# A change to a kernel

A Trainium2 kernel in Tile. Each change is traced through the code before it is run; then its result is given, and at the end why.

## The inputs

From the reference program:

~~~python
kernel_name = 'mk_macaron_d4_jaxref_r8_82cc13'
~~~

The reference program's inputs, by name, type and shape:

~~~text
L0_attn_x: float32 [2, 512, 256]
L0_attn_q_w: float32 [256, 256]
L0_attn_k_w: float32 [256, 256]
L0_attn_v_w: float32 [256, 256]
L0_attn_g_w: float32 [256, 256]
L0_attn_out_w: float32 [256, 256]
L0_attn_fc1_w: float32 [256, 1024]
L0_attn_fc1_b: float32 [1024]
L0_attn_fc2_w: float32 [1024, 256]
L0_attn_fc2_b: float32 [256]
L0_attn_retn_norm_w: float32 [256]
L0_attn_final_norm_w: float32 [256]
L0_ffn_wg_router: float32 [32, 256]
L0_ffn_w_gate: float32 [32, 256, 176]
L0_ffn_w_up: float32 [32, 256, 176]
L0_ffn_w_down: float32 [32, 176, 256]
L0_ffn_ws_gate: float32 [256, 352]
L0_ffn_ws_up: float32 [256, 352]
L0_ffn_ws_down: float32 [352, 256]
L1_attn_Wq: float32 [256, 256]
L1_attn_bq: float32 [256]
L1_attn_Wk: float32 [256, 256]
L1_attn_bk: float32 [256]
L1_attn_Wv: float32 [256, 256]
L1_attn_bv: float32 [256]
L1_attn_Wo: float32 [256, 256]
L1_attn_bo: float32 [256]
L1_attn_Wi: float32 [256, 1]
L1_attn_bi: float32 [1]
L1_ffn_weight: float32 [256, 256]
L1_ffn_bias: float32 [256]
L2_attn_W_in: float32 [256, 1288]
L2_attn_conv_w: float32 [768, 4]
L2_attn_conv_b: float32 [768]
L2_attn_dt_bias: float32 [8]
L2_attn_A_log: float32 [8]
L2_attn_D_param: float32 [8]
L2_attn_norm_w: float32 [512]
L2_attn_W_out: float32 [512, 256]
L2_ffn_wg: float32 [256, 8]
L2_ffn_W: float32 [8, 256, 256]
L2_ffn_b: float32 [8, 256]
L3_attn_in_proj_w: float32 [256, 8512]
L3_attn_conv_w: float32 [4352, 4]
L3_attn_conv_b: float32 [4352]
L3_attn_dt_bias: float32 [64]
L3_attn_A_log: float32 [64]
L3_attn_D_param: float32 [64]
L3_attn_norm_w: float32 [4096]
L3_attn_out_proj_w: float32 [4096, 256]
L3_ffn_gate_w: float32 [8, 256]
L3_ffn_w1: float32 [8, 256, 176]
L3_ffn_w2: float32 [8, 176, 256]
L3_ffn_w3: float32 [8, 256, 176]
L3_ffn_sw1: float32 [256, 176]
L3_ffn_sw2: float32 [176, 256]
L3_ffn_sw3: float32 [256, 176]
~~~

## The kernel

This version passes the check below. Parts that the changes do not touch are left out, as marked.

~~~python
from contextlib import ExitStack, contextmanager, nullcontext
from functools import partial
from itertools import groupby
import numpy as np
import concourse.bass as bass
import concourse.tile as tile
from concourse import mybir
F32 = mybir.dt.float32
AF = mybir.ActivationFunctionType
ALU = mybir.AluOpType
AX = mybir.AxisListType
I32 = mybir.dt.int32
PSUM = bass.MemoryType.PSUM
DRAM = bass.MemoryType.DRAM
P = 128
B, S, D = 2, 512, 256
T = B * S
NC = T // P
CB = S // P
KD = D // P
EPS = 1e-5
NH, DH = 16, 16
WCOLS = 3072
_CST = {}
def _const_array():
    p = np.arange(P)[:, None]
    f = np.arange(P)[None, :]
    parts = {
        "ident": (p == f),
        "le": np.concatenate([p <= f, np.ones((P, S - P), bool)], 1),
        "gt": (p > f),
        "lt": (p < f),
        "hm": (p // DH == np.arange(8)[None, :]),
# ... lines 34 to 41 stand in the diff
        v = np.asarray(v, np.float32)
        _CST[k] = (at, v.shape[1])
        at += v.shape[1]
        out.append(v)
    return np.ascontiguousarray(np.concatenate(out, 1))
def _retention_tables():
    angle = (1.0 / 10000.0 ** np.linspace(0.0, 1.0, DH // 2)).astype(np.float32)
    ang = (np.arange(S, dtype=np.float32)[:, None] * np.repeat(angle, 2)[None, :]).astype(np.float64)
    sin, cos = np.sin(ang), np.cos(ang)
    sign = np.where(np.arange(DH) % 2 == 0, -1.0, 1.0)
    i = np.arange(S, dtype=np.float64)[:, None]
    decay = np.log(1.0 - 2.0 ** (-5.0 - np.arange(NH, dtype=np.float64)))[None, :]
    norm = np.sqrt(np.cumsum(np.exp(i * decay), 0))
    qf = np.exp(i * decay) / norm
    kf = np.exp(-i * decay) * DH**-0.5
    tabs = []
    for base in (cos, sin * sign):
        rows = [(base[:, None, :] * g[:, :, None]).reshape(S, D) for g in (qf, kf)]
        tabs.append(np.concatenate(rows, 1))
    t = np.stack(tabs, 1).reshape(CB, P, 2, 2 * D).transpose(1, 0, 2, 3)
    return np.ascontiguousarray(t.reshape(P, -1), np.float32)
_const_array()
class Net:
    def __init__(self, ctx, tc, a, out):
        self.ctx, self.tc, self.nc, self.a, self.out = ctx, tc, tc.nc, a, out
        self.keep = ctx.enter_context(tc.tile_pool(name="keep", bufs=1))
        self.wpool = ctx.enter_context(tc.tile_pool(name="weights", bufs=5))
        self.dram = ctx.enter_context(tc.tile_pool(name="hbm", bufs=1, space=DRAM))
        self.turn, self.calls = 0, 0
        self.pending = {}
        self.ahead = None
        nc = self.nc
        self.x = self.keep.tile([P, NC, D], F32, name="x")
        nc.sync.dma_start(
            self.x.rearrange("p (b c) d -> p b c d", b=B),
# ... lines 77 to 82 left out
        self.ident = self.c["ident"]
        self.ones = self.c["le"][:, P : 2 * P]
        self.eps = self.keep.tile([P, 1], F32, name="eps")
        nc.vector.memset(self.eps, EPS)
        self.mhalf = self.keep.tile([P, CB], F32, name="mhalf")
        nc.vector.memset(self.mhalf, -0.5)
    def w(self, name):
        return self.wpool.tile([P, WCOLS], F32, tag="w", name=name)
    def row(self, name, n=D, pool=None):
# ... lines 92 to 104 left out
    @contextmanager
    def in_order(self, tail, engines=("PE", "Activation", "DVE", "Pool")):
        traced = self.nc.cur_bb.bb.instructions
        last = traced[-1]
        yield
        start = next(k for k in reversed(range(len(traced))) if traced[k] is last) + 1
        for i in traced[start:]:
            e = i.engine.name
            if e in engines:
                if e in tail:
                    self.tc.add_manual_dep(
                        i,
                        tail[e].name,
                        mybir.DependencyInfo(mybir.DependencyClass.NoSync, mybir.DependencyReason.DATA),
                        reason="in_order",
                    )
                tail[e] = i
# ... lines 122 to 127 left out
    def prepare_next(self):
        if self.ahead:
            ahead, self.ahead = self.ahead, None
            ahead()
    def transpose_tokens(self, src, dst, psum, half):
        for k in range(KD):
            ps = psum.tile([P, S], F32, tag="mm", name="ps_tr")
            for j in range(CB):
                self.nc.tensor.transpose(
                    ps[:, j * P : (j + 1) * P], src[:, j, k * P : (k + 1) * P], self.ident
                )
            self.evac(dst[:, k, half * S : (half + 1) * S], ps)
# ... lines 140 to 148 left out
    def layernorm(self, pool, xn, b):
        nc = self.nc
        mv = self.moments(pool, b)
        rstd = pool.tile([P, CB], F32, name=f"ln_rstd{b}")
        nc.gpsimd.tensor_scalar(rstd, mv[:, :, 1], EPS, None, ALU.add)
        nc.gpsimd.tensor_tensor(rstd, rstd, self.mhalf, ALU.pow)
        for cc in range(CB):
            c = b * CB + cc
            nc.vector.tensor_scalar(
                xn[:, cc, :], self.x[:, c, :], mv[:, cc, 0:1], rstd[:, cc : cc + 1], ALU.subtract, ALU.mult
            )
    def layernorm_T(self, es, psum):
        xT = es.enter_context(self.tc.tile_pool(name="xT", bufs=1)).tile([P, KD, T], F32, name="xT")
        p = es.enter_context(self.tc.tile_pool(name="ln", bufs=1))
        def row(b):
            xn = p.tile([P, CB, D], F32, tag="xn", name="xn")
            self.layernorm(p, xn, b)
            self.transpose_tokens(xn, xT, psum, b)
        return xT, row
    def rms(self, pool, out, h, w):
# ... lines 169 to 171 left out
        nc.vector.tensor_reduce(r, out, AX.X, ALU.add)
# ... lines 173 to 175 left out
    def topk(self, pool, s, e, k):
# ... lines 177 to 184 left out
        thr = m8[:, :, k - 1 : k].to_broadcast([P, NC, e])
        nc.vector.tensor_tensor(gt, s, thr, ALU.is_gt)
        nc.vector.tensor_tensor(eq, s, thr, ALU.is_equal)
        nc.vector.tensor_reduce(need, gt, AX.X, ALU.add)
        nc.vector.tensor_scalar(need, need, -1.0, float(k), ALU.mult, ALU.add)
        for c in range(NC):
            nc.vector.tensor_tensor_scan(cum[:, c, :], self.ones[:, :e], eq[:, c, :], 0.0, ALU.mult, ALU.add)
        nc.vector.tensor_tensor(cum, cum, need.unsqueeze(2).to_broadcast([P, NC, e]), ALU.is_le)
# ... lines 193 to 195 left out
    def logits(self, pool, psum, xT, wT, e):
        lg = pool.tile([P, NC, e], F32, name="lg")
        ps = psum.tile([P, NC, e], F32, tag="mm", name="ps_lg")
        for c in range(NC):
            for k in range(KD):
                self.nc.tensor.matmul(
                    ps[:, c, :], xT[:, k, c * P : (c + 1) * P], wT[:, k, :], start=(k == 0), stop=(k == KD - 1)
                )
        self.nc.vector.tensor_copy(lg, ps)
        return lg
    def router_weights(self, pool, psum, hbm, e):
        nc = self.nc
        w = pool.tile([e, D], F32, name="router")
        nc.sync.dma_start(w, hbm)
        wT = pool.tile([P, KD, e], F32, name="routerT")
        ps = psum.tile([P, KD, e], F32, tag="mm", name="ps_rt")
        for k in range(KD):
            nc.tensor.transpose(ps[:, k, :], w[:, k * P : (k + 1) * P], self.ident[:e, :e])
        nc.vector.tensor_copy(wT, ps)
        return wT
# ... lines 216 to 228 left out
    def shared_unit(self, work, psA, psM, xT, blocks, half, scale):
        nc = self.nc
        cols = slice(half * S, (half + 1) * S)
        acc = [psA.tile([P, 2, D], F32, tag="acc", name=f"acc{i}") for i in range(2)]
        def front(gv, uv, bw):
            pg = psM.tile([P, S], F32, tag="mm", name="pg")
            pu = psM.tile([P, S], F32, tag="mm", name="pu")
            for ps, wv in ((pg, gv), (pu, uv)):
                for k in range(KD):
                    nc.tensor.matmul(ps[:bw], wv[:, k, :], xT[:, k, cols], start=(k == 0), stop=(k == KD - 1))
            s = work.tile([P, S], F32, tag="s", name="s")
            h = work.tile([P, S], F32, tag="h", name="h")
            nc.scalar.activation(s[:bw], pg[:bw], AF.Silu)
            nc.vector.scalar_tensor_tensor(h[:bw], s[:bw], scale, pu[:bw], ALU.mult, ALU.mult)
            return h
        def back(h, dv, bw, first, last):
            for tc_ in range(CB):
                nc.tensor.matmul(
                    acc[tc_ // 2][:, tc_ % 2, :],
                    h[:bw, tc_ * P : (tc_ + 1) * P],
                    dv,
                    start=first and tc_ % 2 == 0,
                    stop=last,
                    skip_group_check=True,
                )
        pending = None
        for n, (gv, uv, dv, bw) in enumerate(blocks):
            h = front(gv, uv, bw)
            if pending is not None:
                back(*pending)
            pending = (h, dv, bw, n == 0, n == len(blocks) - 1)
        back(*pending)
        for i in range(2):
            c0 = half * CB + 2 * i
            nc.vector.tensor_tensor(self.x[:, c0 : c0 + 2, :], self.x[:, c0 : c0 + 2, :], acc[i], ALU.add)
    def comb_transposed(self, pool, psum, comb, groups):
        ct = pool.tile([8, groups, T], F32, name="combT")
        for g in range(groups):
            for half in range(B):
                ps = psum.tile([8, S], F32, tag="mm", name="ps_ct")
                for j in range(CB):
                    self.nc.tensor.transpose(
                        ps[:, j * P : (j + 1) * P], comb[:, half * CB + j, g * 8 : (g + 1) * 8], self.ident
                    )
                self.evac(ct[:, g, half * S : (half + 1) * S], ps)
# ... lines 274 to 284 stand in the diff
            nc.vector.tensor_tensor(pre[:, c + 1, :], pre[:, c, :], mask[:, c, :], ALU.add)
        pos = psM.tile([P, NC + 1, e], F32, tag="mm", name="ps_pos")
        nc.tensor.matmul(pos, self.ones, pre, start=True, stop=False, skip_group_check=True)
        nc.tensor.matmul(pos[:, :NC, :], self.c["lt"], mask, start=False, stop=True, skip_group_check=True)
        first = tp.tile([P, NC], F32, name="sl_first")
        nc.vector.tensor_scalar(first, self.c["icol"], float(r), float(r - 1), ALU.mult, ALU.add)
        row = tp.tile([P, NC, e], F32, name="sl_row")
        for c in range(NC):
            nc.vector.tensor_tensor_scan(row[:, c, :], self.ones[:, :e], mask[:, c, :], 0.0, ALU.mult, ALU.add)
        nc.vector.tensor_tensor(row, row, first.unsqueeze(2).to_broadcast([P, NC, e]), ALU.add)
        full = sb.tile([P, 1], F32, name="sl_full")
        nc.vector.tensor_reduce(full, pos[:, NC, :], AX.X, ALU.max)
        keep = tp.tile([P, NC, e], F32, name="sl_keep")
        nc.vector.scalar_tensor_tensor(keep, pos[:, :NC, :], float(cap), mask, ALU.is_lt, ALU.mult)
        v = tp.tile([P, NC, e], F32, name="sl_v")
        nc.vector.scalar_tensor_tensor(v, pos[:, :NC, :], -4096.0, keep, ALU.add, ALU.mult)
        vi = tp.tile([P, 3, NC * e], I32, name="sl_vi")
        vf = v.rearrange("p c e -> p (c e)")
        nc.vector.tensor_scalar(vi[:, 0, :], vf, 4096.0, None, ALU.add)
        nc.vector.tensor_scalar(vi[:, 1, :], vi[:, 0, :], 5, None, ALU.logical_shift_right)
# ... lines 305 to 338 stand in the diff
        nc.vector.tensor_scalar(tf, pt, 0.0, 65536.0, ALU.is_equal, ALU.mult)
        nc.vector.scalar_tensor_tensor(put, pt, -float(r), tf, ALU.add, ALU.add)
        nc.vector.tensor_scalar(get, put, r.bit_length() - 1, None, ALU.logical_shift_right)
        return get, put, full
    def experts_sparse(self, ew, ps, xes, table, rows, lists, w, ex, f, tiles, per):
        nc = self.nc
        get, put = lists
        FH = f // 2
        g, up, down = w
        last = rows.shape[0] - 1
        def load(e):
            t = self.w("we")
            wgu = t[:, : 2 * KD * f].rearrange("p (n k f) -> p n k f", k=KD, n=2)
            wd = t[:FH, 2 * KD * f : 2 * KD * f + 2 * D].rearrange("p (q d) -> p q d", q=2)
            nc.sync.dma_start(wgu[:, 0], g[e].rearrange("(p k) f -> p k f", k=KD))
            nc.sync.dma_start(wgu[:, 1], up[e].rearrange("(p k) f -> p k f", k=KD))
            nc.sync.dma_start(wd, down[e].rearrange("(p q) d -> p q d", q=2))
            return wgu, wd
        def gather(n, e, js):
            xe = xes[n % len(xes)]
            for i, j in enumerate(js):
                nc.gpsimd.indirect_dma_start(
                    xe[:, i, :],
                    None,
                    table,
                    bass.IndirectOffsetOnAxis(get[:, e * per + j : e * per + j + 1], 0),
# ... lines 365 to 367 left out
            return xe
        def turn_x(n, xe, nt):
            pt = ps.tile([P, KD, nt * P], F32, name="ps_xe")
            for k in range(KD):
                for i in range(nt):
                    nc.tensor.transpose(pt[:, k, i * P : (i + 1) * P], xe[:, i, k:D:KD], self.ident)
            xeT = ew.tile([P, KD, nt * P], F32, name=f"xeT{n % 2}")
            self.evac(xeT, pt)
            return xeT
        def hidden(n, e, xe, xeT, wgu, nt):
            h = ew.tile([P, nt, f], F32, name=f"he{n % 2}")
            for i in range(nt):
# ... lines 380 to 384 left out
                s = ew.tile([P, f], F32, name=f"se{i}")
                nc.scalar.activation(s, pg[:, 0, :], AF.Silu)
                nc.vector.scalar_tensor_tensor(
                    h[:, i, :], s, xe[:, i, D + e : D + e + 1], pg[:, 1, :], ALU.mult, ALU.mult
                )
            return h
        def turn_h(n, h, nt):
            pt = ps.tile([FH, 2, nt * P], F32, name="ps_he")
            for q in range(2):
                for i in range(nt):
                    nc.tensor.transpose(pt[:, q, i * P : (i + 1) * P], h[:, i, q::2], self.ident)
            hT = ew.tile([FH, 2, nt * P], F32, name=f"hT{n % 2}")
            self.evac(hT, pt)
            return hT
        def down_(n, e, js, hT, wd):
            nt = len(js)
            y = ew.tile([P, nt, D], F32, name=f"ye{n % 4}")
            py = ps.tile([P, nt, D], F32, name=f"ps_ye{n % 2}")
            for i in range(nt):
# ... lines 404 to 408 left out
            for i, j in enumerate(js):
                put_rows = nc.gpsimd.indirect_dma_start(
                    rows,
                    bass.IndirectOffsetOnAxis(put[:, e * per + j : e * per + j + 1], 0),
                    y[:, i, :],
                    None,
                    bounds_check=last,
                    oob_is_err=False,
                )
                for other in self.puts:
                    self.tc.declare_no_dep(put_rows.ins, other.ins, reason="no two slots have one row")
                self.puts.append(put_rows)
        AHEAD = 4
        units = [(e, tiles[i : i + 2]) for e in ex for i in range(0, len(tiles), 2)]
        N = len(units)
        st, held = {}, {}
        def fetch(n):
            e, js = units[n]
            if e not in held:
                held[e] = load(e)
            st[n] = [held[e], gather(n, e, js)]
        for n in range(min(AHEAD, N)):
            fetch(n)
        for n in range(N + 2):
            if n + AHEAD < N:
                fetch(n + AHEAD)
            if n < N:
                st[n].append(turn_x(n, st[n][1], len(units[n][1])))
            if 0 <= n - 2 < N:
                st[n - 2].append(turn_h(n - 2, st[n - 2][3], len(units[n - 2][1])))
            if 0 <= n - 1 < N:
                (wgu, _), xe, xeT = st[n - 1][:3]
                e, js = units[n - 1]
                st[n - 1].append(hidden(n - 1, e, xe, xeT, wgu, len(js)))
            if 0 <= n - 2 < N:
                down_(n - 2, *units[n - 2], st[n - 2][4], st[n - 2][0][1])
                del st[n - 2]
    def moe(self, pre, names, E, F, K, FS, PER, tiles, cap, r, scores, scale):
        nc, tc, a = self.nc, self.tc, self.a
        router, wg, wu, wd, sg, su, sd = (a[pre + n] for n in names)
        RW = D + E
# ... lines 450 to 460 stand in the diff
                psA = fs.enter_context(tc.tile_pool(name="f0a", bufs=2, space=PSUM))
                psM = fs.enter_context(tc.tile_pool(name="f0m", bufs=4, space=PSUM))
                psL = fs.enter_context(tc.tile_pool(name="f0l", bufs=2, space=PSUM))
                xT = fs.enter_context(tc.tile_pool(name="xT", bufs=1)).tile([P, KD, T], F32, name="xT")
                work = fs.enter_context(tc.tile_pool(name="f0w", bufs=2))
# ... lines 466 to 478 stand in the diff
                    for c in range(NC):
                        nc.gpsimd.dma_start(rv[c, :, :K, :], zero.unsqueeze(1).to_broadcast([P, K, D]))
                m = sb.tile([P, NC], F32, name="m")
                scores(s, m)
                mask = self.topk(sb, s, E, K)
                get, put, full = self.slot_lists(lists, sb, psL, mask, E, PER * P, cap, r)
                nc.vector.tensor_tensor(s, s, mask, ALU.mult)
                nc.vector.tensor_reduce(m, s, AX.X, ALU.add)
                nc.vector.tensor_scalar(m, m, 1e-20, None, ALU.add)
                nc.vector.reciprocal(m, m)
                nc.vector.tensor_scalar(m, m, scale, None, ALU.mult)
# ... lines 490 to 507 stand in the diff
                for i in range(2):
                    nc.sync.dma_start(y2[:, i], rv[c0 + i, :, :K, :])
                for i in range(2):
                    y, xc, n = y2[:, i], self.x[:, c0 + i, :], K
                    if n == 6:
                        nc.vector.tensor_tensor(y[:, 0:3], y[:, 0:3], y[:, 3:6], ALU.add)
# ... lines 514 to 516 left out
        for b in range(B):
            self.pending[b] = partial(add_rows, b)
    def l0_ffn(self):
        nc = self.nc
        E, K = 32, 6
        def softmax(s, m):
            mb = m.unsqueeze(2).to_broadcast([P, NC, E])
            nc.vector.tensor_reduce(m, s, AX.X, ALU.max)
            nc.vector.tensor_tensor(s, s, mb, ALU.subtract)
            nc.scalar.activation(s, s, AF.Exp)
            nc.vector.tensor_reduce(m, s, AX.X, ALU.add)
# ... lines 528 to 530 left out
        self.moe("L0_ffn_", names, E, 176, K, 352, 4, [0, 1], 2 * (T * K // E), 8, softmax, 0.5)
    @contextmanager
    def l3_weights(self):
        self.mixer_constants("L3_attn_", 64)
        yield
    def l3_ffn(self):
        def sigmoid(s, m):
# ... lines 538 to 543 stand in the diff
        for n, name in enumerate(("q_w", "k_w", "v_w", "g_w", "out_w")):
            self.nc.sync.dma_start(w1[:, :, n, :], a[pre + name].rearrange("(k p) d -> p k d", p=P))
# ... lines 546 to 551 stand in the diff
        HQ = 32
        NQ = P // HQ
        NG = NH // NQ
        assert NQ == NG
        with ExitStack() as es:
            sb = es.enter_context(tc.tile_pool(name="a0", bufs=1))
            wk = es.enter_context(tc.tile_pool(name="a0w", bufs=2))
# ... lines 559 to 566 stand in the diff
            nc.gpsimd.memset(half, -0.5)
            h0 = sb.tile([P, NC, D], F32, name="h0")
            rstd = sb.tile([P, NC], F32, name="ln_rstd")
            rr = sb.tile([P, NC], F32, name="ln_rr")
            nb = sb.tile([P, NC], F32, name="ln_nb")
            mvs = {}
            def scales(b):
# ... lines 574 to 586 stand in the diff
                ts.append(sb.tile([P, 2, NH, HQ], F32, name=f"t{i}"))
                nc.gpsimd.memset(ts[i], 0.0)
            for i in range(4):
                vas.append(sb.tile([P, NH, HQ], F32, name=f"va{i}"))
                nc.gpsimd.memset(vas[i], 0.0)
                nc.gpsimd.memset(vas[i][:, :, DH : DH + 1], 1.0)
            for i in range(3):
                kvs.append(sb.tile([P, NG, P], F32, name=f"kv{i}"))
                nc.gpsimd.memset(kvs[i], 0.0)
            S_ = [dict() for _ in range(NC)]
            def norm(c):
                hn = wk.tile([P, D], F32, tag="hn", name="hn")
                nc.vector.tensor_scalar(
                    hn, self.x[:, c, :], mvs[c // CB][:, c % CB, 0:1], rr[:, c : c + 1], ALU.subtract, ALU.mult
                )
                nc.scalar.activation(
                    h0[:, c, :], self.x[:, c, :], AF.Identity, bias=nb[:, c : c + 1], scale=rstd[:, c : c + 1]
                )
                pt = psM.tile([P, KD, P], F32, tag="mm", name="pt_h")
                for k in range(KD):
                    nc.tensor.transpose(pt[:, k, :], hn[:, k * P : (k + 1) * P], self.ident)
                hT = wk.tile([P, KD, P], F32, tag="hT", name="hT")
                for k in range(KD):
                    nc.scalar.mul(hT[:, k, :], pt[:, k, :], nw[:, k : k + 1])
                S_[c]["hT"] = hT
            def project(c):
                cc, hT = c % CB, S_[c].pop("hT")
                pq = psM.tile([P, 2 * D], F32, tag="mm", name="pq")
                for k in range(KD):
                    nc.tensor.matmul(pq, hT[:, k, :], w1[:, k, 0:2, :], start=(k == 0), stop=(k == KD - 1))
                pv = psM.tile([P, 2, D], F32, tag="mm", name="pv")
# ... lines 618 to 624 left out
                sn2 = tab[:, cc, 1, :].rearrange("p (n two) -> p n two", two=2)
# ... lines 626 to 628 left out
                nc.vector.tensor_tensor(t1, pq, tab[:, cc, 0, :], ALU.mult)
# ... lines 630 to 641 left out
            def turn(c):
                cc, t, va = c % CB, S_[c].pop("t"), S_[c]["va"]
                for n, name in ((1, "kT"), (0, "qT")):
                    pt = psM.tile([P, NG, P], F32, tag="mm", name="pt_" + name)
                    for g in range(NG):
                        nc.tensor.transpose(
                            pt[:, g, :], t[:, n, g * NQ : (g + 1) * NQ, :].rearrange("p h d -> p (h d)"), self.ident
                        )
                    S_[c][name] = wk.tile([P, NG, P], F32, tag=name, name=name)
                    nc.scalar.copy(S_[c][name], pt)
                if cc < CB - 1:
                    kv, old = kvs[c % 3], kvs[(c - 1) % 3]
                    pk = psM.tile([P, NG, P], F32, tag="mm", name="pkv")
                    for g in range(NG):
# ... lines 656 to 662 left out
                    for r in range(NQ):
                        q = slice(r * HQ, (r + 1) * HQ)
# ... lines 665 to 668 left out
            def scores(c):
                s = S_[c]
                qT, kT = s["qT"], s.pop("kT")
                ps = [psS.tile([P, NG, P], F32, tag=f"s{r}", name=f"ps_s{r}") for r in range(NQ)]
                for g in range(NG):
                    for r in range(NQ):
                        q = slice(r * HQ, (r + 1) * HQ)
                        nc.tensor.matmul(ps[r][:, g, :], kT[q, g, :], qT[q, g, :], start=True, stop=True)
                s["sT"] = []
                for r in range(NQ):
                    sT = wk.tile([P, NG, P], F32, tag=f"sT{r}", name=f"sT{r}", bufs=1)
                    nc.vector.tensor_tensor(
                        sT, ps[r], self.c["le"][:, :P].unsqueeze(1).to_broadcast([P, NG, P]), ALU.mult
                    )
                    s["sT"].append(sT)
            def values(c):
                s = S_[c]
                cc, va, sT, qT = c % CB, s.pop("va"), s.pop("sT"), s.pop("qT")
                po = psS.tile([P, NG, P], F32, tag="o", name="po")
                for g in range(NG):
                    for r in range(NQ):
                        nc.tensor.matmul(
# ... lines 691 to 695 left out
                            skip_group_check=True,
                        )
                if cc > 0:
                    for g in range(NG):
                        nc.tensor.matmul(
# ... lines 701 to 705 left out
                            skip_group_check=True,
                        )
                s["oT"] = wk.tile([P, NG, P], F32, tag="oT", name="oT")
                nc.scalar.copy(s["oT"], po)
            def gate(c):
                s = S_[c]
                oT, sg = s.pop("oT"), s.pop("sg")
                pt = psM.tile([P, NG, P], F32, tag="mm", name="pt_o")
                for g in range(NG):
                    nc.tensor.transpose(pt[:, g, :], oT[:, g, :], self.ident)
                p3 = pt.rearrange("p g (h d) -> p (g h) d", d=HQ)
# ... lines 717 to 727 left out
                nc.vector.tensor_reduce(ss, sq, AX.X, ALU.add)
                nc.vector.tensor_tensor(ss, ss, den, ALU.mult)
                nc.vector.tensor_tensor(ss, ss, den, ALU.mult)
                nc.vector.tensor_scalar(ss, ss, 1.0 / DH, EPS, ALU.mult, ALU.add)
                nc.gpsimd.tensor_tensor(ss, ss, half, ALU.pow)
                nc.gpsimd.tensor_tensor(ss, ss, den, ALU.mult)
                nc.gpsimd.tensor_tensor(od, od, ss.unsqueeze(2).to_broadcast([P, NH, DH]), ALU.mult)
                s["od"] = od.rearrange("p h d -> p (h d)")
            def turn_back(c):
                od = S_[c].pop("od")
                pt = psM.tile([P, KD, P], F32, tag="mm", name="pt_d")
                for k in range(KD):
                    nc.tensor.transpose(pt[:, k, :], od[:, k * P : (k + 1) * P], self.ident)
                S_[c]["odT"] = wk.tile([P, KD, P], F32, tag="odT", name="odT")
                nc.scalar.copy(S_[c]["odT"], pt)
# ... lines 743 to 745 left out
                pw = psM.tile([P, D], F32, tag="mm", name="pw")
# ... lines 747 to 755 left out
            def mlp_in(b):
                bs = slice(b * CB, (b + 1) * CB)
                nc.vector.tensor_scalar(ssq[:, bs], ssq[:, bs], 1.0 / D, EPS, ALU.mult, ALU.add)
                nc.gpsimd.tensor_tensor(ssq[:, bs], ssq[:, bs], half[:, :CB], ALU.pow)
# ... lines 760 to 764 left out
                for k in range(KD):
                    pt = psM.tile([P, CB, P], F32, tag="mm", name="pt_m")
                    for cc in range(CB):
                        nc.tensor.transpose(pt[:, cc, :], hm[cc][:, k * P : (k + 1) * P], self.ident)
                    nc.scalar.mul(mT[b][:, k, :], pt.rearrange("p c t -> p (c t)"), fw[:, k : k + 1])
# ... lines 770 to 782 left out
                    py = psS.tile([P, D], F32, tag=f"s{cc % 4}", name="py")
# ... lines 784 to 821 left out
    def l1_ffn_ahead(self):
        nc, tc = self.nc, self.tc
        self.bwT = self.keep.tile([P, KD, D], F32, name="bwT")
        self.hb = self.row("L1_ffn_bias")
        with tc.tile_pool(name="f1p", bufs=1) as sb, tc.tile_pool(name="f1pm", bufs=2, space=PSUM) as psM:
# ... lines 827 to 829 left out
            nc.vector.tensor_reduce(al, w, AX.X, ALU.add, apply_absolute_value=True)
# ... lines 831 to 837 left out
            for k in range(KD):
                ps = psM.tile([P, D], F32, tag="mm", name="ps_bw")
                for c in range(KD):
                    nc.tensor.transpose(ps[:, c * P : (c + 1) * P], bw[:, c, k * P : (k + 1) * P], self.ident)
                nc.vector.tensor_scalar(self.bwT[:, k, :], ps, 0.5, None, ALU.mult)
            nc.vector.tensor_scalar(self.hb, self.hb, 0.5, None, ALU.mult)
    def l1_ffn(self):
        nc, tc = self.nc, self.tc
        with ExitStack() as es:
            psM = es.enter_context(tc.tile_pool(name="f1m", bufs=8, space=PSUM))
            xT, row = self.layernorm_T(es, psM)
            for b in range(B):
                row(b)
                xb = self.x[:, b * CB : (b + 1) * CB, :]
                nc.vector.tensor_tensor(xb, xb, self.hb.unsqueeze(1).to_broadcast([P, CB, D]), ALU.add)
                for c in range(b * CB, (b + 1) * CB):
                    ps = psM.tile([P, D], F32, tag="mm", name="ps_y")
                    for k in range(KD):
                        nc.tensor.matmul(
                            ps, xT[:, k, c * P : (c + 1) * P], self.bwT[:, k, :], start=(k == 0), stop=(k == KD - 1)
                        )
                    nc.vector.tensor_tensor(self.x[:, c, :], self.x[:, c, :], ps, ALU.add)
    def l1_attn(self):
# ... lines 861 to 866 left out
        with ExitStack() as es:
            psS = es.enter_context(tc.tile_pool(name="a1s", bufs=1, space=PSUM))
            psM = es.enter_context(tc.tile_pool(name="a1m", bufs=2, space=PSUM))
            sb = es.enter_context(tc.tile_pool(name="a1", bufs=1))
# ... lines 871 to 876 left out
            bv, bo, bi = self.row(pre + "bv"), self.row(pre + "bo"), self.row(pre + "bi", 1)
            before = sb.tile([P, CB, S], F32, name="before")
            for cc in range(CB):
                nc.vector.tensor_scalar(
                    before[:, cc, :], self.c["jrow"], self.c["icol"][:, cc : cc + 1], None, ALU.is_lt
                )
            xn = sb.tile([P, NC, D], F32, name="xn")
            xT = sb.tile([P, KD, T], F32, name="xT")
            for b in range(B):
                xr = xn[:, b * CB : (b + 1) * CB, :]
                self.layernorm(sb, xr, b)
                self.transpose_tokens(xr, xT, psM, b)
                xb = self.x[:, b * CB : (b + 1) * CB, :]
                nc.vector.tensor_tensor(xb, xb, bo.unsqueeze(1).to_broadcast([P, CB, D]), ALU.add)
            pi = psM.tile([P, NC], F32, tag="mm", name="pi")
            for c in range(NC):
                for k in range(KD):
                    nc.tensor.matmul(
                        pi[:, c : c + 1],
                        xT[:, k, c * P : (c + 1) * P],
# ... lines 897 to 902 left out
            ge = sb.tile([P, NC], F32, name="ge")
# ... lines 904 to 906 left out
            kept = sb.tile([P, B], F32, name="kept")
            qT = sb.tile([P, KD, T], F32, name="qT")
            for b in range(B):
                bs = slice(b * CB, (b + 1) * CB)
                pb = psM.tile([P, S], F32, tag="mm", name="pb")
                for cc in range(CB):
                    c = b * CB + cc
                    nc.tensor.transpose(
                        pb[:, cc * P : (cc + 1) * P], imp[:, c : c + 1].to_broadcast([P, P]), self.ident
# ... lines 916 to 918 left out
                for cc in range(CB):
# ... lines 920 to 923 left out
                    nc.scalar.activation(t, t, AF.Copy, accum_out=ge[:, c : c + 1])
                    t = sb.tile([P, S], F32, tag="cmp", name="cmp2", bufs=4)
                    nc.vector.scalar_tensor_tensor(t, ib, me, before[:, cc, :], ALU.is_equal, ALU.mult)
                    nc.vector.scalar_tensor_tensor(t, ib, me, t, ALU.is_gt, ALU.add)
                    nc.scalar.activation(t, t, AF.Copy, accum_out=rank[:, c : c + 1])
                nc.vector.tensor_scalar(mask[:, bs], rank[:, bs], float(keep_min), None, ALU.is_lt)
                nc.vector.scalar_tensor_tensor(mask[:, bs], ge[:, bs], float(tidx), mask[:, bs], ALU.is_le, ALU.max)
                for cc in range(CB):
                    c = b * CB + cc
                    nc.vector.tensor_scalar(
                        place[:, c, :],
                        self.c["jrow"][:, :P],
                        rank[:, c : c + 1],
                        mask[:, c : c + 1],
                        ALU.is_equal,
                        ALU.mult,
                    )
                for m in range(KD):
                    pq = psM.tile([P, S], F32, tag="mm", name="pq")
                    for k in range(KD):
                        nc.tensor.matmul(
                            pq,
                            wt[:, k, 0, m * P : (m + 1) * P],
                            xT[:, k, b * S : (b + 1) * S],
# ... lines 948 to 955 left out
                px = psM.tile([P, KD + 1, P], F32, tag="mm", name="px")
# ... lines 957 to 976 left out
                pk = psM.tile([P, KD, P], F32, tag="mm", name="pk")
# ... lines 978 to 997 left out
                pv = psM.tile([P, D], F32, tag="mm", name="pv")
# ... lines 999 to 1008 left out
            Q = 4
            NQ = NH // Q
# ... lines 1011 to 1027 left out
            def turn(n):
                p = st[n]
                pt = psS.tile([P, Q, P], F32, name=f"ps_t{n % 2}")
# ... lines 1031 to 1056 left out
            def project(c):
                of = outs.pop(c)
                pt = psM.tile([P, KD, P], F32, tag="mm", name="pt2")
# ... lines 1060 to 1063 left out
                pw = psM.tile([P, D], F32, tag="mm", name="pw")
# ... lines 1065 to 1068 left out
            N = len(units)
# ... lines 1070 to 1079 left out
    def l2_weights(self):
        nc, tc, a = self.nc, self.tc, self.a
        E = 8
        pre = "L2_ffn_"
        self.mixer_constants("L2_attn_", 8)
        with tc.tile_pool(name="f2keep", bufs=1) as keep:
# ... lines 1086 to 1090 left out
            with tc.tile_pool(name="f2pm", bufs=4, space=PSUM) as psM:
# ... lines 1092 to 1097 left out
                            ps = psM.tile([P, 2, KD, P], F32, tag="mm", name="ps_w8")
# ... lines 1099 to 1108 left out
    def l2_ffn(self):
        nc, tc = self.nc, self.tc
        E = 8
        with ExitStack() as es:
            psM = es.enter_context(tc.tile_pool(name="f2m", bufs=8, space=PSUM))
            xT, row = self.layernorm_T(es, psM)
# ... lines 1115 to 1119 left out
            oh = sb.tile([P, NC, E], F32, name="oh")
# ... lines 1121 to 1136 left out
                pb = psM.tile([P, D], F32, tag="mm", name="pb")
# ... lines 1138 to 1140 left out
                    ps = psM.tile([P, 2, D], F32, tag="mm", name="ps_y")
# ... lines 1142 to 1150 left out
    def mixer_constants(self, pre, nh):
        nc, tc, a = self.nc, self.tc, self.a
        NX = nh * 64 // P
        R = NX + 2
# ... lines 1155 to 1158 left out
        with tc.tile_pool(name=pre + "c", bufs=1) as sb, tc.tile_pool(name=pre + "cp", bufs=1, space=PSUM) as ps:
# ... lines 1160 to 1170 left out
            pt = ps.tile([P, 7, R], F32, name="pt_c")
# ... lines 1172 to 1182 left out
    def mamba(self, pre, win, wout, nh):
        nc, tc, a = self.nc, self.tc, self.a
        HP, HG = 64, 8
        DI = nh * HP
        NG = nh // HG
# ... lines 1188 to 1192 left out
        with ExitStack() as es:
            psM = es.enter_context(tc.tile_pool(name=pre + "m", bufs=3, space=PSUM))
            xT, row = self.layernorm_T(es, psM)
            sb = es.enter_context(tc.tile_pool(name=pre + "s", bufs=1))
            dram = es.enter_context(tc.tile_pool(name=pre + "h", bufs=1, space=DRAM))
            psA = es.enter_context(tc.tile_pool(name=pre + "a", bufs=1, space=PSUM))
# ... lines 1199 to 1212 left out
            rows = dram.tile([2, NG, NC, HG * P], F32, name="rows")
            wk = es.enter_context(tc.tile_pool(name=pre + "w", bufs=2))
            def decay_sums(b):
                bs = slice(b * CB, (b + 1) * CB)
# ... lines 1217 to 1220 left out
                pd = psM.tile(sh, F32, tag="mm", name="pd")
# ... lines 1222 to 1244 left out
                ps = psM.tile([nh, S], F32, tag="mm", name="ps_row")
# ... lines 1246 to 1261 left out
                ps = psM.tile(sh, F32, tag="mm", name="ps_cum")
# ... lines 1263 to 1265 left out
                    ps = psM.tile(sh, F32, tag="mm", name="ps_dec")
# ... lines 1267 to 1270 left out
                pp = psM.tile([P, S], F32, tag="mm", name="pp")
# ... lines 1272 to 1282 left out
            CT = sb.tile([P, T], F32, name="CT")
# ... lines 1284 to 1291 left out
                pb = psM.tile([P, CB, P], F32, tag="mm", name="pb")
                pm = psM.tile([P, CB, P], F32, tag="mm", name="pm")
# ... lines 1294 to 1325 left out
            def prep_front(u, m):
                wo, g = u["wo"], u["g"]
                silu = conv(u["wx"][:, :, m * P : (m + 1) * P], g * NM + m, u["b"], u["xc"][:, m, :])
                def rest():
# ... lines 1330 to 1332 left out
            def prep_back(u, m):
                pt = psM.tile([P, CB, P], F32, tag="mm", name="pt")
# ... lines 1335 to 1339 left out
            def fetch(u, cc):
                c = u["b"] * CB + cc
                k = {"u": u, "cc": cc, "c": c, "hs": slice(u["g"] * HG, (u["g"] + 1) * HG)}
                if cc % 2 == 0:
                    lms[u["b"], u["g"]] = wk.tile([P, 2, HG, P], F32, tag="lm", name="lm")
                k["lm2"] = lms[u["b"], u["g"]]
                k["lm"] = k["lm2"][:, cc % 2]
                nc.sync.dma_start(k["lm"].rearrange("p h t -> p (h t)"), rows[0, u["g"], c].partition_broadcast(P))
                if cc > 0:
                    k["ce"] = wk.tile([P, HG, P], F32, tag="ce", name="ce", bufs=3)
                    nc.sync.dma_start(
                        k["ce"].rearrange("p h t -> p (h t)"), rows[1, u["g"], c].partition_broadcast(P)
                    )
                return k
# ... lines 1354 to 1371 left out
                pz = psM.tile([P, NM, P], F32, tag="mm", name="pz")
# ... lines 1373 to 1389 left out
            def main(k):
                u, cc, c, state = k["u"], k["cc"], k["c"], k["u"]["state"]
                py = k["py"] = psA.tile([P, NM, P], F32, name="py")
                for m in range(NM):
# ... lines 1394 to 1396 left out
                    for n, (w, v) in enumerate(srcs):
                        for i in range(2):
                            h = 2 * m + i
                            nc.tensor.matmul(
# ... lines 1401 to 1405 left out
                                skip_group_check=True,
# ... lines 1407 to 1412 left out
                    pst = psM.tile([P, HG, HP], F32, tag="mm", name="pst")
# ... lines 1414 to 1434 left out
            def project(k):
                u, cc = k["u"], k["cc"]
                for m in range(NM):
                    nc.tensor.matmul(
# ... lines 1439 to 1443 left out
                        skip_group_check=True,
                    )
            def add_row(b):
                pr = psM.tile([P, CB], F32, tag="mm", name="pr")
# ... lines 1448 to 1467 left out
            NS = len(steps)
# ... lines 1469 to 1496 left out
            tail = {}
            for s in range(NS):
# ... lines 1499 to 1501 left out
                k, ahead = ks[s], s + 2 < NS
                with self.in_order(tail):
# ... lines 1504 to 1512 left out
                    rest = prep_front(unit(n + 1), cc) if nxt else None
# ... lines 1514 to 1566 left out
        at = 0
# ... lines 1568 to 1577 left out
def build(inputs, stages=STAGES):
# ... lines 1579 to 1581 left out
    arrays, args = {}, {}
    for name, v in given.items():
        v = np.ascontiguousarray(v)
        arrays[f"in_{name}_dram"] = v
        args[name] = nc.dram_tensor(f"in_{name}_dram", v.shape, mybir.dt.from_np(v.dtype), kind="ExternalInput").ap()
# ... lines 1587 to 1595 left out
~~~

## The check

Each version is built for the chip and then run in the instruction-level simulator with its race detector on. The run must end, and the outputs must be finite and agree with the reference within bounds. A version can fail by a data race, a semaphore race, a deadlock, NaN or inf, wrong values, a read of memory that it has not written, or a refusal by the build. The simulator fills memory that was never written with NaN and refuses most reads of bytes that still belong to an earlier tile. Tile gives a tile its slot at its first write; tiles of one tag take their slots in the order in which the code first writes them, while other ready work may be reordered; a deadlock over slots is found when the kernel is built. The race detector takes semaphore waits and drains, with what follows from them, as order. Queue order serves between TensorE's matmuls and transposes, except in the row-tile case below; on another engine it does not order a compute instruction's write after an earlier compute instruction's read, whatever the distance. It also counts as data races, when nothing orders them, two engines on one PSUM bank and 32-partition quadrant, reads included; two matmuls from different row tiles of one tiling mode into one bank and quadrant; and two Pool instructions in which different Q7 cores both read or both write the same 16 partitions, the cores being counted from each operand's start partition. A wait on an engine's compute instruction covers its earlier compute instructions. Most reads of SBUF or PSUM bytes last written under another tensor's name are refused, padding included.

## Change 1, to the kernel above

~~~diff
--- before.py
+++ after.py
@@ -34,8 +34,7 @@
         "desc": np.broadcast_to(8 - np.arange(8)[None, :], (P, 8)),
         "jrow": np.broadcast_to(np.arange(S)[None, :], (P, S)),
         "icol": np.arange(NC)[None, :] * P + p,
-        "gd16": (p // 16 == np.arange(8)[None, :]),
-        "gd32": (p // 32 == np.arange(4)[None, :]),
+        "own": (p // 16 % 2 == np.arange(2)[None, :]),
     }
     at, out = 0, []
     for k, v in parts.items():
@@ -274,11 +273,10 @@
         return ct
     def slot_lists(self, sb, tp, psM, mask, e, n, cap, r):
         nc = self.nc
-        LO = 32
+        LO, CT = 32, 32
         HI = n // LO
-        diag = self.c[f"gd{HI}"]
-        GE = P // HI
-        NG = e // GE
+        ET = CT // HI
+        NG = e // (ET * P // CT)
         pre = tp.tile([P, NC + 1, e], F32, name="sl_pre")
         nc.vector.memset(pre[:, 0, :], 0.0)
         for c in range(NC):
@@ -305,34 +303,52 @@
         nc.vector.tensor_scalar(vi[:, 2, :], vi[:, 0, :], 31, None, ALU.bitwise_and)
         hl = tp.tile([P, 2, NC * e], F32, name="sl_hl")
         nc.vector.tensor_copy(hl, vi[:, 1:3, :])
-        hl = hl.rearrange("p n (c e) -> p n c e", c=NC)
-        jr = self.c["jrow"]
-        ld = tp.tile([P, NG, LO], F32, name="sl_ld")
-        for g in range(NG):
-            ge = slice(g * GE, (g + 1) * GE)
-            oh = tp.tile([P, NC, GE, HI], F32, tag="sl_oh", name="sl_oh", bufs=2)
-            ol = tp.tile([P, NC, GE, LO], F32, tag="sl_ol", name="sl_ol", bufs=2)
-            for out, w, i in ((oh, HI, 0), (ol, LO, 1)):
+        oh = tp.tile([P, NC * e, HI], F32, name="sl_oh")
+        ol = tp.tile([P, LO, NC * e], F32, name="sl_ol")
+        rf = row.rearrange("p c e -> p (c e)")
+        if e > 8:
+            for j in range(LO):
+                nc.vector.tensor_scalar(ol[:, j, :], hl[:, 1, :], float(j), None, ALU.is_equal)
+            for j in range(HI):
+                nc.vector.scalar_tensor_tensor(oh[:, :, j], hl[:, 0, :], float(j), rf, ALU.is_equal, ALU.mult)
+        else:
+            for out, w, i in ((ol, LO, 1), (oh.rearrange("p n h -> p h n"), HI, 0)):
                 nc.vector.tensor_tensor(
                     out,
-                    hl[:, i, :, ge].unsqueeze(3).to_broadcast([P, NC, GE, w]),
-                    jr[:, :w].unsqueeze(1).unsqueeze(1).to_broadcast([P, NC, GE, w]),
+                    hl[:, i, :].unsqueeze(1).to_broadcast([P, w, NC * e]),
+                    self.c["jrow"][:, :w].unsqueeze(2).to_broadcast([P, w, NC * e]),
                     ALU.is_equal,
                 )
-            nc.vector.tensor_tensor(oh, oh, row[:, :, ge].unsqueeze(3).to_broadcast([P, NC, GE, HI]), ALU.mult)
-            ps = psM.tile([P, GE, LO], F32, tag="mm", name="ps_sl")
-            for c in range(NC):
-                nc.tensor.matmul(ps, oh[:, c], ol[:, c], start=(c == 0), stop=(c == NC - 1))
-            t = tp.tile([P, GE, LO], F32, name="sl_t", tag="sl_t", bufs=2)
-            nc.vector.tensor_tensor(t, ps, diag.unsqueeze(2).to_broadcast([P, GE, LO]), ALU.mult)
-            nc.vector.tensor_reduce(ld[:, g, :], t.rearrange("p e l -> p l e"), AX.X, ALU.add)
+            nc.vector.tensor_tensor(oh, oh, rf.unsqueeze(2).to_broadcast([P, NC * e, HI]), ALU.mult)
+        ps = psM.tile([P, NG, LO, ET], F32, tag="mm", name="ps_sl")
+        for c in range(NC):
+            for g in range(NG):
+                for q in range(P // CT):
+                    k = c * e + (g * P // CT + q) * ET
+                    nc.tensor.matmul(
+                        ps[q * CT : (q + 1) * CT, g],
+                        oh[:, k : k + ET, :].rearrange("p e h -> p (e h)"),
+                        ol[:, :, k : k + ET],
+                        start=(c == 0 and g == 0),
+                        stop=(c == NC - 1),
+                        skip_group_check=True,
+                    )
+        ld = tp.tile([P, NG, LO], F32, name="sl_ld")
+        if ET == 1:
+            nc.vector.tensor_copy(ld, ps[:, :, :, 0])
+        else:
+            own = self.c["own"]
+            nc.vector.tensor_scalar(ld, ps[:, :, :, 0], own[:, 0:1], None, ALU.mult)
+            nc.vector.scalar_tensor_tensor(ld, ps[:, :, :, 1], own[:, 1:2], ld, ALU.mult, ALU.add)
         nt = e * n // P
-        ldr = self.dram.tile([NG, P, LO], F32, name=f"sl_dram{self.calls}")
-        nc.scalar.dma_start(ldr.rearrange("g p l -> p g l"), ld)
-        lr = tp.tile([nt, P], F32, name="sl_rows")
-        nc.scalar.dma_start(lr, ldr.rearrange("g (r q) l -> (g r) (q l)", q=P // LO))
-        pt = psM.tile([P, nt], F32, tag="mm", name="ps_slt")
-        nc.tensor.transpose(pt, lr, self.ident[:nt, :nt])
+        pt = psM.tile([P, NG, P // 4], F32, tag="mm", name="ps_slt")
+        for g in range(NG):
+            for q in range(4):
+                nc.tensor.matmul(
+                    pt[q * LO : (q + 1) * LO, g, :], ld[:, g, :], self.ident[:, q::4], start=(g == 0), stop=True,
+                    skip_group_check=True,
+                )
+        pt = pt.rearrange("p g j -> p (g j)")
         get = sb.tile([P, nt], I32, name="sl_get")
         put = sb.tile([P, nt], I32, name="sl_put")
         tf = tp.tile([P, nt], F32, name="sl_f")
@@ -450,11 +466,10 @@
         self.calls += 1
         with ExitStack() as es:
             lists = es.enter_context(tc.tile_pool(name="f0li", bufs=1))
-            ew = es.enter_context(tc.tile_pool(name="f0e", bufs=1))
             table = self.dram.tile([T, RW], F32, name=f"table{self.calls}")
             rows = self.dram.tile([r * T, D], F32, name=f"rows{self.calls}")
             rv = rows.rearrange("(c p n) d -> c p n d", p=P, n=r)
-            xes = [ew.tile([P, 2, RW], F32, name=f"xe{i}") for i in range(6)]
+            xes = [lists.tile([P, 2, RW], F32, name=f"xe{i}") for i in range(6)]
             for t in xes:
                 nc.gpsimd.memset(t, 0.0)
             with ExitStack() as fs:
@@ -466,13 +481,15 @@
                 sb = fs.enter_context(tc.tile_pool(name="f0", bufs=1))
                 with tc.tile_pool(name="ln", bufs=1) as lp:
                     tv = table[:, :D].rearrange("(b c p) d -> b p c d", p=P, b=B)
-                    for b in range(B):
-                        xn = lp.tile([P, CB, D], F32, name=f"xn{b}")
-                        self.layernorm(lp, xn, b)
-                        nc.scalar.dma_start(tv[b], xn)
-                        self.transpose_tokens(xn, xT, psM, b)
-                rT = self.router_weights(sb, psM, router, E)
-                s = self.logits(sb, psM, xT, rT, E)
+                    rT = self.router_weights(sb, psM, router, E)
+                    tail = {}
+                    with self.in_order(tail, ("PE",)):
+                        for b in range(B):
+                            xn = lp.tile([P, CB, D], F32, name=f"xn{b}")
+                            self.layernorm(lp, xn, b)
+                            nc.scalar.dma_start(tv[b], xn)
+                            self.transpose_tokens(xn, xT, psM, b)
+                        s = self.logits(sb, psM, xT, rT, E)
                 if cap < T:
                     zero = lists.tile([P, D], F32, name="zero")
                     nc.vector.memset(zero, 0.0)
@@ -490,18 +507,21 @@
                 nc.vector.tensor_tensor(s, s, m.unsqueeze(2).to_broadcast([P, NC, E]), ALU.mult)
                 nc.scalar.dma_start(table[:, D:].rearrange("(c p) e -> p c e", p=P), s)
                 blocks = self.load_shared(sg, su, sd, FS)
-                for half in range(B):
-                    self.shared_unit(work, psA, psM, xT, blocks, half, 0.5)
+                with tc.issue_after(tail["PE"]):
+                    for half in range(B):
+                        self.shared_unit(work, psA, psM, xT, blocks, half, 0.5)
                 over = lists.tile([1, 1], I32, name="over")
                 nc.vector.tensor_scalar(over, full[0:1, :], float(len(tiles) * P), None, ALU.is_gt)
+            ew = es.enter_context(tc.tile_pool(name="f0e", bufs=1))
             with tc.tile_pool(name="f0p", bufs=1, space=PSUM) as psE:
                 self.puts = []
                 args = (table, rows, (get, put), (wg, wu, wd), list(range(E)), F)
+                self.experts_sparse(ew, psE, xes, *args, tiles, PER)
+            self.prepare_next()
+            with tc.tile_pool(name="f0q", bufs=1, space=PSUM) as psE:
                 some = nc.values_load(over[0:1, 0:1], min_val=0, max_val=1)
                 with tc.If(some > 0):
                     self.experts_sparse(ew, psE, xes, *args, list(range(len(tiles), -(-cap // P))), PER)
-                self.experts_sparse(ew, psE, xes, *args, tiles, PER)
-        self.prepare_next()
         def add_rows(b):
             for c0 in range(b * CB, (b + 1) * CB, 2):
                 y2 = self.w("y2")[:, : 2 * K * D].rearrange("p (c n d) -> p c n d", c=2, n=K)
@@ -538,6 +558,11 @@
             self.nc.scalar.activation(s, s, AF.Sigmoid)
         names = ("gate_w", "w1", "w3", "w2", "sw1", "sw3", "sw2")
         self.moe("L3_ffn_", names, 8, 176, 2, 176, 8, [0, 1, 2], T, 2, sigmoid, 0.5 * 2.5)
+    @contextmanager
+    def l0_weights(self):
+        with self.tc.tile_pool(name="l0keep", bufs=1) as sb:
+            self.tab = sb.tile([P, CB, 2, 2 * D], F32, name="tab")
+            yield
     def l0_attn_ahead(self):
         a, pre = self.a, "L0_attn_"
         w1 = self.w("w1")[:, : KD * 5 * D].rearrange("p (k n d) -> p k n d", k=KD, n=5)
@@ -546,6 +571,7 @@
         nw, fw = self.col(pre + "retn_norm_w", D), self.col(pre + "final_norm_w", D)
         fb1, fb2 = self.col(pre + "fc1_b", a[pre + "fc1_w"].shape[1]), self.row(pre + "fc2_b")
         self.w1 = w1, nw, fw, fb1, fb2
+        self.nc.sync.dma_start(self.tab.rearrange("p c s d -> p (c s d)"), a["tab"])
     def l0_attn(self):
         nc, tc, a = self.nc, self.tc, self.a
         pre = "L0_attn_"
@@ -559,8 +585,7 @@
             psS = es.enter_context(tc.tile_pool(name="a0s", bufs=1, space=PSUM))
             psM = es.enter_context(tc.tile_pool(name="a0m", bufs=3, space=PSUM))
             w1, nw, fw, fb1, fb2 = self.w1
-            tab = sb.tile([P, CB, 2, 2 * D], F32, name="tab")
-            nc.sync.dma_start(tab.rearrange("p c s d -> p (c s d)"), a["tab"])
+            tab = self.tab
             F = a[pre + "fc1_w"].shape[1]
             NF = F // P
             half = sb.tile([P, NH], F32, name="half")
@@ -574,13 +599,10 @@
                 bs = slice(b * CB, (b + 1) * CB)
                 mv = mvs[b] = self.moments(sb, b)
                 var = mv[:, :, 1]
-                nc.gpsimd.tensor_scalar(rr[:, bs], var, EPS, None, ALU.add)
-                nc.gpsimd.tensor_tensor(rstd[:, bs], rr[:, bs], half[:, :CB], ALU.pow)
-                nc.gpsimd.tensor_tensor(rr[:, bs], rstd[:, bs], rstd[:, bs], ALU.mult)
-                nc.gpsimd.tensor_tensor(rr[:, bs], rr[:, bs], var, ALU.mult)
-                nc.gpsimd.tensor_scalar(rr[:, bs], rr[:, bs], EPS, None, ALU.add)
+                nc.gpsimd.tensor_scalar(rr[:, bs], var, 1.0 + EPS, EPS * EPS, ALU.mult, ALU.add)
                 nc.gpsimd.tensor_tensor(rr[:, bs], rr[:, bs], half[:, :CB], ALU.pow)
-                nc.gpsimd.tensor_tensor(rr[:, bs], rr[:, bs], rstd[:, bs], ALU.mult)
+                nc.gpsimd.tensor_scalar(rstd[:, bs], var, EPS, None, ALU.add)
+                nc.gpsimd.tensor_tensor(rstd[:, bs], rstd[:, bs], half[:, :CB], ALU.pow)
                 nc.vector.scalar_tensor_tensor(nb[:, bs], mv[:, :, 0], -1.0, rstd[:, bs], ALU.mult, ALU.mult)
             ts, vas, kvs = [], [], []
             for i in range(2):
~~~

### Trace

1. Hunks in order.
- Constants: `gd16` and `gd32` go; `own` [128,2] comes in.
- `slot_lists` head: `CT=32`, `ET = CT // HI`, new `NG`.
- `slot_lists` body: whole `sl_oh` and `sl_ol` tiles; column-tiled matmuls into `ps_sl` (tag "mm" of `psL`, bufs=2); `ld`; the DRAM round trip is replaced by matmuls into `ps_slt`.
- `moe`: `xes` moves to pool `lists`; `ew` opens later.
- `router_weights` moves first; layernorm, transposes and logits go under `in_order` on PE.
- `shared_unit` goes under `issue_after`; the main `experts_sparse` now precedes the `If`; `prepare_next()` moves inside `es`; new PSUM pool `f0q`.
- `l0_weights` with pool `l0keep` and `self.tab`; the `tab` DMA moves to `l0_attn_ahead`.
- `scales`: `rr` and `rstd` rewritten.

2. Shapes. L0: e=32, PER=4, n=512, HI=16, ET=2, NG=32//(2·4)=4, nt=128. L3: e=8, n=1024, HI=32, ET=1, NG=2, nt=64. `ps` is 4·32·2=256 fp32 (1 KiB) in L0 and 64 fp32 in L3, one bank each. The stationary operand is [128, ET·HI=32], matching the 32 output partitions; `(e h)` is contiguous in `oh`. The largest `k` in L0 is 7·32+15·2=254, and k+ET=256 is the edge of `NC*e`. `pt` is NG·32 = 128 or 64 columns, equal to nt.

3. Do four groups g in one bank spoil each other's sums? `start=(c == 0 and g == 0)` gives each quadrant q exactly one start. The Trainium skill, PSUM — Partial Sum Buffer, states that a start clears the bits of the whole bank on the quadrants written, and that a matmul without it overwrites where the bit is clear. At c=0, g=1..3 write disjoint columns with clear bits and overwrite; c=1..7 accumulate. All operands span partitions 0–127, so these are column tiles of one row tile, and queue order serves. The order within a quadrant matters: g=0 must precede g=1, and the two write disjoint bytes. All are ready at the same time, waiting on the same `oh`, `ol` and slot; whether the scheduler keeps code order between them is not printed. `shared_unit` relies on the same form with `start=first and tc_ % 2 == 0`, which lowers the doubt without removing it.

4. `pt`: `start=(g == 0)`, once per quadrant, then g≥1 overwrite fresh columns. Each `ld[:, g, :]` is fully written by the same vector instructions, so all become ready together. Tag "mm" holds `pos`, `ps`, `pt` in two slots: `pos` is last read by `v`, before `oh` exists, so `pt` takes its slot while `ps` holds the other. No cycle arises.

5. Values in L0. Output partition q·32 + el·16 + h holds expert (4g+q)·2+el = 8g + p//16, with h = p%16, as in the old layout (GE=8). Column (l, e') is wanted for e'=el, and `own[:, e']` is `p // 16 % 2 == e'`, which selects it. Each of the two `ld` instructions has one PSUM tensor input; `own` is an SBUF pointer scalar. In L3 partition q·32+h holds expert 4g+q, again the old layout with GE=4, and ET=1 leaves no cross terms.

6. The turn. Old: `lr[(g r), (q l)] = ld[4r+q, g, l]`, transposed to `pt[q·32+l, g·32+r]`. New: `pt[q·32+l, g, j] = Σ_p ld[p,g,l]·ident[p, q+4j] = ld[4j+q, g, l]`. Identical. For g=3, j=31, q=3 this reads partition 127. The values are integers up to about 8·1024, products with 1 and 0 only.

7. One-hots. `hl` stays [P,2,NC·e]; `rf` is `(c e)` in the same order. For e>8 the loops write all 32 planes of `ol` and all 16 columns of `oh`. For e=8 the `zip`-like tuple writes `ol` from `hl[:,1]` and the rearranged `oh` from `hl[:,0]`, then multiplies by `rf`. A dropped entry has vi=4096, hi=128, which matches no j below 32, giving zero as before.

8. SBUF in the front phase. L0: `oh` 16 KiB plus `ol` 32 KiB = 48, against the old 2·4 + 2·8 + 2·1 = 26 KiB: growth of 22. `ew` leaves this phase: `xeT` 2·2, `he` 2·1.4, `se` 1.4, `hT` 2·2, `ye` 4·2, about 20 KiB; `xes` stays. `l0keep` adds 16 KiB if open during this phase. Known: weights 60, `x` 8, constants about 6, `xes` 13.5, `xT` 8, `work` 8, `ln` 8, `tab` 16, one-hots 48, small `sl_` tiles about 11: near 187 of about 208 KiB, with other `keep` tiles unseen. The total cannot be formed exactly; the late opening of `ew` offsets most of the growth.

9. Who opens `l0_weights`? The stage driver near lines 1566–1595 is left out. The diff adds no caller; `l3_weights` and `l2_weights` follow the same naming, which suggests a lookup by name, but this is not printed. `self.tab` is written by the DMA in `l0_attn_ahead` before `l0_attn` reads it, under the same tile.

10. `prepare_next()` before the `If`. `l0_attn_ahead` takes one slot of tag "w" for `w1` and holds it through the `If`, leaving four. Inside the `If` in L0, cap=2·192=384, so tiles are [2]: one unit per expert. At n=0 the code has fetched experts 0–4, five loads, before `down_(0)` at n=2; expert 5 is fetched at n=1 and 6 at n=2. With five slots the old code already issued more loads than slots, so loads wait for release. Does anything needed for a release sit behind such a wait? Loads are on the sync queue alone; `turn_x`, `hidden`, `down_` of unit 0 need only gather 0 and load 0. Gathers do not depend on weights. Four slots therefore drain like five. In L3 the tiles 3..7 give three units per expert, fewer live weights; the small pools of the ahead functions close before `f0q` opens.

11. Swapped order of the two calls. `xes` are zeroed once, then hold finite earlier rows. `self.puts` now spans both calls, so puts inside the `If` declare no dependency on those of the main call; the rows are distinct, as in the reverse order. `ew` names are reused across the `If` boundary, each written before it is read.

12. PE ordering. `in_order` chains transposes and logits in traced order; `tail["PE"]` is the last logits matmul. Router transposes are traced earlier and depend only on a DMA. `shared_unit` waits behind logits, which need nothing from it. Tag "mm" of `psM` is written in code order, and no slot cycle shows.

13. `scales`. Old: rr = (v/(v+ε)+ε)^-½·(v+ε)^-½ = (v+ε(v+ε))^-½ = (v(1+ε)+ε²)^-½, which is the new line. `rstd` is unchanged in value and is written before `nb` reads it. All operands span the same 128 partitions.

14. Weighing. No printed line shows a fault: the index maps agree with the old ones, and the algebra holds. The open points are SBUF space in L0, the unseen caller of `l0_weights`, and slot use across the `If`; each would show at build. The riskiest new access is the shared-bank accumulation in `ps_sl`, closed by `start=(c == 0 and g == 0)`. The version is expected to pass.

Verdict before the run: it passes the check (chance of passing: 66 in 100).

### Result

The version deadlocked.

~~~text
DeadlockException: Deadlock detected!
Tile we_2269 (needed by I-2268, BassTileConditionalBlock from kernel.py::523) is waiting for a slot of tag 'w' of pool 'weights' (bufs=5); only 1 of that tag's slots is held (by w1_2236), but this control-flow block can't start until as many are free as its body uses.
If the tiles on a line above must be live at the same time, raise bufs= for their tag or give some of them another tag.
  line 1615, in kernel: nc, arrays = build(inputs)
  line 1610, in build: with tile.TileContext(nc) as tc:
~~~

## Trying a fix

The message says that the conditional block needs as many free slots of tag 'w' in pool 'weights' (bufs=5) as its body uses, while `w1_2236` holds one. Change 1 put `self.prepare_next()` before `tc.If(some > 0)`; `l0_attn_ahead` there takes `w1` through `self.w("w1")`, and `l0_attn` reads it only after the block. The body's `fetch` asks for four experts, then a fifth, before `down_` of unit 0, so it likely fills all five slots, and four remain. Step 10 let its loads wait one by one, but a block starts as one unit. The holder must come after the block. Raising bufs would cost 12 KiB per partition and might let the body use the new slot too. The old place outside `es` also spares `ew` and `xes`. Both `moe` calls share the line.

~~~diff
--- before.py
+++ after.py
@@ -518,9 +518,9 @@
                 args = (table, rows, (get, put), (wg, wu, wd), list(range(E)), F)
                 self.experts_sparse(ew, psE, xes, *args, tiles, PER)
-            self.prepare_next()
             with tc.tile_pool(name="f0q", bufs=1, space=PSUM) as psE:
                 some = nc.values_load(over[0:1, 0:1], min_val=0, max_val=1)
                 with tc.If(some > 0):
                     self.experts_sparse(ew, psE, xes, *args, list(range(len(tiles), -(-cap // P))), PER)
+        self.prepare_next()
         def add_rows(b):
             for c0 in range(b * CB, (b + 1) * CB, 2):
~~~

With `w1` first written after the block, only the shared and main-call weight tiles precede it, and those all have last uses that do not wait for the block, so five slots come free. The patch adds no tile and restores a place that passed before. What may still show is a fault behind the deadlock: the order of the starts in `ps_sl`. It has no printed sign against it. Chance of passing: 77 in 100.

The patched version passed the check.

The pass confirms that the deadlock came from a slot held across the block; it was not run on a chip. The line that sets `self.ahead` is left out. That `prepare_next()` runs `l0_attn_ahead` there is inferred from the name `w1_2236` in the message, and the pass agrees with it. The patch cures the fault and gives up the place of the `w1` and `tab` loads ahead of the block. "The holder must come after the block" is too strong: the message also offers "some of them another tag". Whether the call could stay inside `es`, after the block, is untested.

## Why change 1 failed

The rule comes from the message: a control-flow block "can't start until as many are free as its body uses". The earlier kernel had the same `self.w("we")` inside the `If`, but `prepare_next()` came after it, so `w1` held no slot yet.

On a chip. The build stops while the instructions are being ordered, so no program exists and nothing reaches a chip.

The trace in hindsight. Step 10 reached the place: `w1` takes a slot "and holds it through the `If`, leaving four". It then concluded, for L0, "Four slots therefore drain like five." That argument treated the body as straight-line code and assumed without checking that slots are handed out the same way inside an `If`.

The printed code gave the count: 32 `we` loads in the L0 body, `bufs=5` on "weights", and one slot held by a tile whose reader comes after the block. Step 14 listed "slot use across the `If`" as open and still forecast a pass.

In step 11 the word "now" misleads: `self.puts` spanned both calls before the change too. The counts in step 2 and the algebra in step 13 hold on recount.

To carry over. When a tile may be held across a control-flow block, such as a `tc.If`, whose body uses the same pool tag, count the slots free at entry against the slots the body cycles through. Tiles of that tag that the body does not use and that are released only after the block deadlock the build if the body uses more slots than they leave free.
